# Aggregation loop regrouped: narrower node windows, and the relation products and window additions done once per half round of four groups

A Trainium2 kernel in raw Bass, reviewed for correctness before it was run.

## The reference

~~~python
import numpy as np
import jax
import jax.numpy as jnp
def _softmax(x, axis=-1):
    return jax.nn.softmax(x, axis=axis)
def _gelu(x):
    return jax.nn.gelu(x, approximate=True)
def _silu(x):
    return jax.nn.silu(x)
def _sigmoid(x):
    return jax.nn.sigmoid(x)
def _layernorm(x, axis=-1, eps=1e-05):
    m = jnp.mean(x, axis=axis, keepdims=True)
    v = jnp.var(x, axis=axis, keepdims=True)
    return (x - m) / jnp.sqrt(v + eps)
def _scatter_add(tgt, idx, src, axis=0):
    return tgt.at[idx].add(src)
def _segment_sum(src, seg, n):
    return jax.ops.segment_sum(src, seg, n)
kernel_name = 'mk_gnn_resnorm_d1_gnn_r8_ba2033'
def setup_inputs(seed: int=0):
    np.random.seed(seed)
    _w = jnp.asarray
    def _rec_inputs():
        import jax
        import jax.numpy as jnp
        _gk = jax.random.key(seed)
        x = -0.000202 + 1 * jax.random.normal(jax.random.fold_in(_gk, 1), (6250, 128), jnp.float32)
        _s = jax.random.randint(jax.random.fold_in(_gk, 2), (100000,), 0, 6250, jnp.int32)
        _d = jax.random.randint(jax.random.fold_in(_gk, 3), (100000,), 0, 6250, jnp.int32)
        _loop = jnp.arange(6250, dtype=jnp.int32)
        src = jnp.concatenate([_s, _d, _loop])
        dst = jnp.concatenate([_d, _s, _loop])
        _o = jnp.argsort(dst, stable=True)
        src = src[_o]
        dst = dst[_o]
        edge_type_8 = jax.random.randint(jax.random.fold_in(_gk, 12), (206250,), 0, 8, jnp.int32)
        return (x, src, dst, edge_type_8)
    x, src, dst, edge_type_8 = _rec_inputs()
    def _L0_gnn_setup():
        import jax, jax.numpy as jnp
        import numpy as np
        N_NODES = 6250
        N_EDGES = 80000
        D_FEAT = 128
        NUM_RELS = 8
        EPS = 0.0
        key = jax.random.key(seed)
        k_feat, k_w, k_et, k_src, k_dst = jax.random.split(key, 5)
        feat = jax.random.normal(k_feat, (N_NODES, D_FEAT), dtype=jnp.float32)
        W = jax.random.normal(k_w, (NUM_RELS, D_FEAT, D_FEAT), dtype=jnp.float32) * 0.05
        etypes = jax.random.randint(k_et, (N_EDGES,), 0, NUM_RELS, dtype=jnp.int32)
        src = jax.random.randint(k_src, (N_EDGES,), 0, N_NODES, dtype=jnp.int32)
        dst = jax.random.randint(k_dst, (N_EDGES,), 0, N_NODES, dtype=jnp.int32)
        return {'feat': feat, 'W': W, 'etypes': etypes, 'src': src, 'dst': dst}
    _L0_gnn_all = _L0_gnn_setup()
    _L0_gnn_in = {k: v for k, v in _L0_gnn_all.items() if k in ('W',)}
    del _L0_gnn_all
    return {'x': x, 'src': src, 'dst': dst, 'edge_type_8': edge_type_8, 'L0_gnn_W': _L0_gnn_in['W']}
def reference(x, src, dst, edge_type_8, L0_gnn_W):
    import jax
    import jax.numpy as jnp
    def _L0_gnn_ref(feat, W, etypes, src, dst):
        import jax, jax.numpy as jnp
        import numpy as np
        N_NODES = 6250
        N_EDGES = 80000
        D_FEAT = 128
        NUM_RELS = 8
        EPS = 0.0
        n_nodes = feat.shape[0]
        num_rels = W.shape[0]
        x = feat[src]
        m = jnp.zeros_like(x)
        for r in range(num_rels):
            mask = (etypes == r)[:, None]
            m = m + jnp.where(mask, x, 0.0) @ W[r]
        neigh = jax.ops.segment_sum(m, dst, num_segments=n_nodes)
        return (1.0 + EPS) * feat + neigh
    x = _layernorm(x + _L0_gnn_ref(x, L0_gnn_W, edge_type_8, src, dst), axis=-1)
    return x
_drawn_inputs = setup_inputs
def setup_inputs(seed=0):
    import zlib
    import numpy as np
    out = dict(_drawn_inputs(seed))
    spreads = {}
    factors = {}
    for name, (base, spread) in spreads.items():
        noise = np.random.default_rng([zlib.crc32(name.encode()), seed]).standard_normal(out[name].shape)
        drawn = base * np.exp(spread * noise) if base else spread * noise
        out[name] = jnp.asarray(drawn.astype(out[name].dtype))
    for name, factor in factors.items():
        out[name] = (out[name] * factor).astype(out[name].dtype)
    return out
~~~

## The kernel before

This version passed the check below.

~~~python
import concourse.bass as bass
from concourse import mybir
from contextlib import ExitStack
FP32 = mybir.dt.float32
I32 = mybir.dt.int32
ALU = mybir.AluOpType
ACT = mybir.ActivationFunctionType
AX = mybir.AxisListType
EPS = 1e-5
P = 128
CH = 4
GE = CH * P
WIN = 32
SLOTS = 8
BANK = 512
PAD_TYPE = 65536
def build(nc, x, src, dst, etype, W, out):
    N, D = x.shape
    E = src.shape[0]
    R = W.shape[0]
    KEYS = WIN * R
    GROUPS = -(-E // GE)
    ROUNDS = GROUPS // SLOTS
    REST = GROUPS - ROUNDS * SLOTS
    BLOCKS = -(-GROUPS // P)
    FULL = E // GE - (BLOCKS - 1) * P
    TAIL = E - (E // GE) * GE
    XT = N // ROUNDS
    assert XT * ROUNDS == N and XT <= P and TAIL > 0 and 0 < REST < SLOTS
    NODE_WINS = -(-N // BANK)
    ACC = NODE_WINS * BANK
    assert ACC >= N + WIN
    TILES = -(-N // P)
    PER = BANK // D
    BATCHES = -(-TILES // PER)
    ctx = ExitStack()
    with ctx:
        def sb(name, shape, dt=FP32):
            return ctx.enter_context(nc.sbuf_tensor(name, shape, dt))
        def ps(name):
            return ctx.enter_context(nc.psum_tensor(name, [P, BANK], FP32))
        def sem(name):
            return ctx.enter_context(nc.semaphore(name))
        src_raw = sb("src_raw", [P, BLOCKS, GE], I32)
        dst_raw = sb("dst_raw", [P, BLOCKS, GE], I32)
        typ_raw = sb("typ_raw", [P, BLOCKS, GE], I32)
        src_f = sb("src_f", [P, BLOCKS, GE])
        dst_f = sb("dst_f", [P, BLOCKS, GE])
        typ_f = sb("typ_f", [P, BLOCKS, GE])
        key_f = sb("key_f", [P, BLOCKS, GE])
        src_t = sb("src_t", [P, BLOCKS * P * CH], I32)
        key_t = sb("key_t", [P, BLOCKS * P * CH])
        typ_t = sb("typ_t", [P, BLOCKS * P * CH])
        dst_t = sb("dst_t", [P, BLOCKS * P * CH])
        bases = sb("bases", [1, GROUPS], I32)
        W_sb = sb("W_sb", [D, R, D])
        iota = sb("iota", [P, R * P])
        pid = sb("pid", [P, 1])
        ident = sb("ident", [P, P])
        ones = sb("ones", [P, 1])
        src_slot = sb("src_slot", [P, SLOTS, CH], I32)
        rows = sb("rows", [P, SLOTS, CH, D])
        onehot = sb("onehot", [P, 2, CH, KEYS])
        z_sb = sb("z_sb", [D, 2, R, WIN])
        acc = sb("acc", [D, ACC])
        x_tile = sb("x_tile", [XT, D])
        stray = sb("stray", [P, BLOCKS * P * CH])
        lowest = sb("lowest", [P, 1])
        highest = sb("highest", [P, 1])
        far = sb("far", [P, 1])
        flag = sb("flag", [1, 1], I32)
        stats = sb("stats", [P, TILES, 6])
        mean_var = sb("mean_var", [P, BATCHES * PER, 2])
        eps = sb("eps", [P, 1])
        std = sb("std", [P, BATCHES * PER])
        rstd = sb("rstd", [P, BATCHES * PER])
        shift = sb("shift", [P, BATCHES * PER])
        y = sb("y", [P, 4, PER, D])
        st_z = sb("st_z", [D, R, P])
        st_msg = sb("st_msg", [P, CH, D])
        st_dst = sb("st_dst", [P, CH])
        st_key1h = key_f[:, 0:2, :].rearrange("p b e -> p (b e)")
        st_dst1h = src_f
        p_iota = ps("p_iota")
        p_turn = [ps("p_turn0"), ps("p_turn1")]
        p_z = [ps("p_z0"), ps("p_z1")]
        p_h = [ps("p_h0"), ps("p_h1")]
        p_x = ps("p_x")
        p_y = [p_turn[0], p_turn[1], p_z[0], p_z[1]]
        src_in = [sem(f"src_in{b}") for b in range(BLOCKS)]
        dst_typ_in = [sem(f"dst_typ_in{b}") for b in range(BLOCKS)]
        bases_in = sem("bases_in")
        w_in = sem("w_in")
        x_in = sem("x_in")
        pads_set = sem("pads_set")
        acc_zero = sem("acc_zero")
        iota_ready = sem("iota_ready")
        iota_in_psum = sem("iota_in_psum")
        ident_ready = sem("ident_ready")
        src_cast = sem("src_cast")
        lists_cast = sem("lists_cast")
        keyed = sem("keyed")
        prep = sem("prep")
        turned = sem("turned")
        turned_out = sem("turned_out")
        landed = [sem(f"landed{s}") for s in range(SLOTS)]
        idx_ready = [sem(f"idx_ready{s}") for s in range(SLOTS)]
        onehot_ready = sem("onehot_ready")
        z_ready = sem("z_ready")
        z_copied = sem("z_copied")
        h_ready = sem("h_ready")
        added = sem("added")
        x_turned = sem("x_turned")
        x_added = sem("x_added")
        far_counted = sem("far_counted")
        far_summed = sem("far_summed")
        flag_ready = sem("flag_ready")
        st_keyed = sem("st_keyed")
        st_idx = sem("st_idx")
        st_landed = sem("st_landed")
        st_onehot = sem("st_onehot")
        st_z_ready = sem("st_z_ready")
        st_z_copied = sem("st_z_copied")
        st_m_ready = sem("st_m_ready")
        st_m_copied = sem("st_m_copied")
        st_dstep = sem("st_dstep")
        st_win = sem("st_win")
        st_sum = sem("st_sum")
        st_added = sem("st_added")
        y_ready = sem("y_ready")
        aggregated = sem("aggregated")
        norm_known = sem("norm_known")
        std_known = sem("std_known")
        rstd_known = sem("rstd_known")
        stats_taken = sem("stats_taken")
        normed = sem("normed")
        stored = [sem(f"stored{i}") for i in range(4)]
        def n_stores(i, upto):
            n = 0
            for b in range(i, upto, 4):
                t0, t1 = b * PER, min(TILES, (b + 1) * PER)
                whole = min(t1, N // P)
                n += (whole > t0) + (whole < t1)
            return n
        def lists(name):
            return {"src": (src, src_raw), "dst": (dst, dst_raw), "typ": (etype, typ_raw)}[name]
        block = ctx.enter_context(nc.Block())
        @block.sync
        def _(sp):
            def load(name, b, done):
                dram, raw = lists(name)
                n = P if b < BLOCKS - 1 else FULL
                e0 = b * P * GE
                sp.dma_start(raw[0:n, b, :], dram[e0:e0 + n * GE].rearrange("(g e) -> g e", e=GE)).then_inc(done, 16)
                if b == BLOCKS - 1:
                    sp.dma_start(raw[n:n + 1, b, 0:TAIL],
                                 dram[e0 + n * GE:E].rearrange("(g e) -> g e", g=1)).then_inc(done, 16)
            load("src", 0, src_in[0])
            load("dst", 0, dst_typ_in[0])
            load("typ", 0, dst_typ_in[0])
            sp.dma_start(bases[0:1, 0:GROUPS - 1],
                         dst[0:(GROUPS - 1) * GE].rearrange("(o g e) -> o g e", o=1, e=GE)[:, :, 0],
                         allow_slow_non_contiguous=True).then_inc(bases_in, 16)
            sp.dma_start(bases[0:1, GROUPS - 1:GROUPS],
                         dst[(GROUPS - 1) * GE:(GROUPS - 1) * GE + 1].rearrange("(o g) -> o g", o=1)).then_inc(bases_in, 16)
            sp.dma_start(W_sb[:, :, :], W.rearrange("r i o -> i r o")).then_inc(w_in, 16)
            sp.dma_start(x_tile[:, :], x[0:XT, :]).then_inc(x_in, 16)
            sp.wait_ge(pads_set, 3)
            for b in range(1, BLOCKS):
                load("src", b, src_in[b])
                load("dst", b, dst_typ_in[b])
                load("typ", b, dst_typ_in[b])
            with sp.Fori(1, ROUNDS) as k:
                sp.wait_ge(x_turned, k)
                sp.dma_start(x_tile[:, :], x[bass.ds(k * XT, XT), :]).then_inc(x_in, 16)
            for b in range(BATCHES):
                t0, t1 = b * PER, min(TILES, (b + 1) * PER)
                whole = min(t1, N // P)
                sp.wait_ge(normed, t1)
                n_dma = 0
                if whole > t0:
                    sp.dma_start(out[t0 * P:whole * P, :].rearrange("(t p) d -> p t d", p=P),
                                 y[:, b % 4, 0:whole - t0, :]).then_inc(stored[b % 4], 16)
                if whole < t1:
                    sp.dma_start(out[whole * P:N, :], y[0:N - whole * P, b % 4, whole - t0, :]).then_inc(stored[b % 4], 16)
            for i in range(4):
                sp.wait_ge(stored[i], 16 * n_stores(i, BATCHES))
        @block.gpsimd
        def _(pool):
            pool.iota(iota[:, :], [[1, R * P]], base=0, channel_multiplier=0,
                      allow_small_or_imprecise_dtypes=True).then_inc(iota_ready, 1)
            pool.iota(pid[:, :], [[1, 1]], base=0, channel_multiplier=1,
                      allow_small_or_imprecise_dtypes=True).then_inc(iota_ready, 1)
            def gather(slot, idx, done):
                for j in range(CH):
                    pool.indirect_dma_start(rows[:, slot, j, :], None, x[:, :],
                                            bass.IndirectOffsetOnAxis(ap=idx[:, j:j + 1], axis=0)).then_inc(done, 16)
            pool.wait_ge(turned_out, 1)
            for s in range(SLOTS):
                gather(s, src_t[:, s * CH:(s + 1) * CH], landed[s])
            with pool.Fori(1, ROUNDS) as k:
                for s in range(SLOTS):
                    pool.wait_ge(turned_out, 1)
                    pool.wait_ge(idx_ready[s], k)
                    gather(s, src_slot[:, s, :], landed[s])
            for s in range(REST):
                pool.wait_ge(idx_ready[s], ROUNDS)
                gather(s, src_slot[:, s, :], landed[s])
            pool.wait_ge(flag_ready, 1)
            with pool.If(pool.value_load(flag[0:1, 0:1]) > 0):
                with pool.Fori(1, GROUPS + 1) as g1:
                    pool.wait_ge(turned_out, 1)
                    pool.wait_ge(st_idx, g1)
                    gather(0, src_slot[:, 0, :], st_landed)
        @block.scalar
        def _(act):
            for b in range(BLOCKS):
                act.wait_ge(src_in[b], 16 if b < BLOCKS - 1 else 32)
                nc.scalar.copy(src_f[:, b, :], src_raw[:, b, :]).then_inc(src_cast, 1)
                for q, table in enumerate((src_t, key_t, typ_t, dst_t)):
                    n = 4 * b + q
                    act.wait_ge(turned, n + 1)
                    nc.scalar.copy(table[:, b * GE:(b + 1) * GE].rearrange("p (g j) -> p g j", j=CH),
                                   p_turn[n % 2][:, :].rearrange("p (j g) -> p g j", j=CH)).then_inc(turned_out, 1)
                    if n == 0:
                        act.wait_ge(iota_ready, 2)
                        nc.scalar.copy(p_iota[:, 0:KEYS], iota[:, 0:KEYS]).then_inc(iota_in_psum, 1)
            def group(k, s, more):
                g = k * SLOTS + s
                first = isinstance(k, int) and k == 0
                act.wait_ge(z_ready, g + 1)
                if not first or s >= 2:
                    act.wait_ge(h_ready, g - 1)
                nc.scalar.copy(z_sb[:, s % 2, :, :],
                               p_z[s % 2][:, 0:KEYS].rearrange("p (d r) -> p r d", r=R)).then_inc(z_copied, 1)
                if more:
                    nc.scalar.copy(src_slot[:, s, :], src_t[:, bass.ds((g + SLOTS) * CH, CH)]).then_inc(idx_ready[s], 1)
            for s in range(SLOTS):
                group(0, s, True)
            with act.Fori(1, ROUNDS - 1) as k:
                for s in range(SLOTS):
                    group(k, s, True)
            for s in range(SLOTS):
                group(ROUNDS - 1, s, s < REST)
            for s in range(REST):
                group(ROUNDS, s, False)
            act.wait_ge(far_summed, 1)
            nc.scalar.copy(flag[0:1, 0:1], p_x[0:1, BANK - 1:BANK]).then_inc(flag_ready, 1)
            act.wait_ge(flag_ready, 1)
            with act.If(act.value_load(flag[0:1, 0:1]) > 0):
                def stray_group(g):
                    first = isinstance(g, int)
                    if not first:
                        act.wait_ge(st_z_ready, g * CH)
                    nc.scalar.copy(src_slot[:, 0, :], src_t[:, bass.ds(g * CH, CH)]).then_inc(st_idx, 1)
                    for j in range(CH):
                        act.wait_ge(st_z_ready, g * CH + (j + 1))
                        for h in range(2):
                            last = nc.scalar.copy(st_z[:, 4 * h:4 * h + 4, :],
                                                  p_turn[h][:, :].rearrange("p (r e) -> p r e", e=P))
                        last.then_inc(st_z_copied, 1)
                        act.wait_ge(st_m_ready, g * CH + (j + 1))
                        nc.scalar.copy(st_msg[:, j, :], p_z[0][:, 0:D]).then_inc(st_m_copied, 1)
                stray_group(0)
                with act.Fori(1, GROUPS) as g:
                    stray_group(g)
            def deviations(b):
                t0, t1 = b * PER, min(TILES, (b + 1) * PER)
                n = min(P, N - t0 * P)
                act.wait_ge(aggregated, t1)
                nc.scalar.activation(std[0:n, t0:t1], mean_var[0:n, t0:t1, 1], ACT.Sqrt,
                                     bias=eps[0:n, 0:1], scale=1.0).then_inc(std_known, 1)
            def normalise(b):
                act.wait_ge(norm_known, b + 1)
                if b >= 4:
                    act.wait_ge(stored[b % 4], 16 * n_stores(b % 4, b))
                for i in range(min(PER, TILES - b * PER)):
                    t = b * PER + i
                    n = min(P, N - t * P)
                    nc.scalar.activation(y[0:n, b % 4, i, :], p_y[b % 4][0:n, i * D:(i + 1) * D], ACT.Identity,
                                         bias=shift[0:n, t:t + 1], scale=rstd[0:n, t:t + 1]).then_inc(normed, 1)
            for b in range(BATCHES):
                deviations(b)
                if b >= 1:
                    normalise(b - 1)
            normalise(BATCHES - 1)
        @block.vector
        def _(dve):
            last = BLOCKS - 1
            nc.vector.memset(src_raw[:, last, :], 0).then_inc(pads_set, 1)
            nc.vector.memset(dst_raw[:, last, :], 0).then_inc(pads_set, 1)
            nc.vector.memset(typ_raw[:, last, :], PAD_TYPE).then_inc(pads_set, 1)
            nc.vector.memset(ones[:, :], 1.0).then_inc(acc_zero, 1)
            nc.vector.memset(eps[:, :], EPS).then_inc(acc_zero, 1)
            dve.wait_ge(iota_ready, 2)
            nc.vector.tensor_scalar(ident[:, :], iota[:, 0:P], pid[:, 0:1], None, ALU.is_equal).then_inc(ident_ready, 1)
            for b in range(BLOCKS):
                dve.wait_ge(dst_typ_in[b], 32 if b < last else 64)
                nc.vector.tensor_copy(dst_f[:, b, :], dst_raw[:, b, :]).then_inc(lists_cast, 1)
                nc.vector.tensor_copy(typ_f[:, b, :], typ_raw[:, b, :]).then_inc(lists_cast, 1)
                dve.wait_ge(lists_cast, 2 * b + 2)
                nc.vector.tensor_scalar(key_f[:, b, :], dst_f[:, b, :], dst_f[:, b, 0:1], float(R),
                                        ALU.subtract, ALU.mult).then_inc(prep, 1)
                dve.wait_ge(prep, b + 1)
                nc.vector.tensor_tensor(key_f[:, b, :], key_f[:, b, :], typ_f[:, b, :], ALU.add).then_inc(keyed, 1)
                if b == 0:
                    nc.vector.memset(acc[:, :], 0.0).then_inc(acc_zero, 1)
            dve.wait_ge(acc_zero, 3)
            dve.wait_ge(iota_in_psum, 1)
            def build_onehot(g, s):
                kt = key_t[:, bass.ds(g * CH, CH)]
                nc.vector.tensor_tensor(onehot[:, s % 2, :, :],
                                        p_iota[:, 0:KEYS].unsqueeze(1).to_broadcast([P, CH, KEYS]),
                                        kt.unsqueeze(2).to_broadcast([P, CH, KEYS]), ALU.is_equal).then_inc(onehot_ready, 1)
            def add_window(g, s, waits_own):
                base = dve.value_load(bases[0:1, bass.ds(g, 1)], min_val=0, max_val=N - 1)
                if waits_own:
                    dve.wait_ge(added, g)
                dve.wait_ge(h_ready, g + 1)
                window = acc[:, bass.ds(base, WIN)]
                nc.vector.tensor_tensor(window, window, p_h[s % 2][:, 0:WIN], ALU.add).then_inc(added, 1)
            def group(k, s):
                g = k * SLOTS + s
                early = isinstance(k, int) and k == 0 and s < 2
                if not early:
                    dve.wait_ge(z_ready, g - 1)
                build_onehot(g, s)
                if not early:
                    add_window(g - 2, s, not (isinstance(k, int) and k == 0 and s == 2))
            def add_residual(k):
                dve.wait_ge(x_turned, k + 1)
                dve.wait_ge(added, (k + 1) * SLOTS - 2)
                nodes = acc[:, bass.ds(k * XT, XT)]
                nc.vector.scalar_tensor_tensor(nodes, p_x[:, 0:XT], 2.0, nodes, ALU.mult, ALU.add).then_inc(x_added, 1)
                dve.wait_ge(x_added, k + 1)
            dve.wait_ge(turned_out, 2)
            dve.wait_ge(bases_in, 32)
            for s in range(SLOTS):
                group(0, s)
            add_residual(0)
            dve.wait_ge(turned_out, 4 * BLOCKS)
            nc.vector.scalar_tensor_tensor(stray[:, :], key_t[:, :], float(PAD_TYPE - R * N), key_t[:, :],
                                           ALU.is_lt, ALU.mult).then_inc(prep, 1)
            nc.vector.tensor_reduce(lowest[:, :], key_t[:, :], AX.X, ALU.min).then_inc(prep, 1)
            dve.wait_ge(prep, BLOCKS + 2)
            nc.vector.tensor_reduce(highest[:, :], stray[:, :], AX.X, ALU.max).then_inc(prep, 1)
            nc.vector.tensor_scalar(far[:, :], lowest[:, :], 0.0, None, ALU.is_lt).then_inc(prep, 1)
            dve.wait_ge(prep, BLOCKS + 4)
            nc.vector.scalar_tensor_tensor(far[:, :], highest[:, :], float(KEYS), far[:, :],
                                           ALU.is_ge, ALU.add).then_inc(far_counted, 1)
            with dve.Fori(1, ROUNDS) as k:
                for s in range(SLOTS):
                    group(k, s)
                add_residual(k)
            for s in range(REST):
                group(ROUNDS, s)
            for g in range(GROUPS - 2, GROUPS):
                add_window(g, g % SLOTS, True)
            dve.wait_ge(added, GROUPS)
            dve.wait_ge(flag_ready, 1)
            with dve.If(dve.value_load(flag[0:1, 0:1]) > 0):
                nc.vector.tensor_scalar(stray[:, :], key_t[:, :], 0.0, None, ALU.is_lt).then_inc(st_keyed, 1)
                nc.vector.tensor_scalar(typ_t[:, :], typ_t[:, :], float(P), pid[:, 0:1], ALU.mult, ALU.add).then_inc(st_keyed, 1)
                dve.wait_ge(st_keyed, 2)
                nc.vector.scalar_tensor_tensor(stray[:, :], key_t[:, :], float(KEYS), stray[:, :],
                                               ALU.is_ge, ALU.add).then_inc(st_keyed, 1)
                nc.vector.tensor_scalar(typ_t[:, :], typ_t[:, :], 1.0, None, ALU.add).then_inc(st_keyed, 1)
                dve.wait_ge(st_keyed, 4)
                nc.vector.tensor_tensor(stray[:, :], stray[:, :], typ_t[:, :], ALU.mult).then_inc(st_keyed, 1)
                dve.wait_ge(st_keyed, 5)
                nc.vector.tensor_scalar(stray[:, :], stray[:, :], -1.0, None, ALU.add).then_inc(st_keyed, 1)
                dve.wait_ge(st_keyed, 6)
                def stray_group(g):
                    first = isinstance(g, int)
                    for j in range(CH):
                        if not (first and j == 0):
                            dve.wait_ge(st_z_ready, g * CH + j)
                        nc.vector.tensor_tensor(st_key1h, iota[:, :],
                                                stray[:, bass.ds(g * CH + j, 1)].to_broadcast([P, R * P]),
                                                ALU.is_equal).then_inc(st_onehot, 1)
                    if not first:
                        dve.wait_ge(st_added, g * NODE_WINS)
                    if not first:
                        dve.wait_ge(st_dstep, g * NODE_WINS)
                    nc.vector.tensor_copy(st_dst[:, :], dst_t[:, bass.ds(g * CH, CH)]).then_inc(st_keyed, 1)
                    with dve.Fori(0, NODE_WINS) as w:
                        n = g * NODE_WINS + w
                        dve.wait_ge(st_keyed, g + 7)
                        nc.vector.tensor_tensor(st_dst1h[:, :, :],
                                                iota[:, 0:BANK].unsqueeze(1).to_broadcast([P, CH, BANK]),
                                                st_dst[:, :].unsqueeze(2).to_broadcast([P, CH, BANK]),
                                                ALU.is_equal).then_inc(st_win, 1)
                        dve.wait_ge(st_win, n + 1)
                        nc.vector.tensor_scalar(st_dst[:, :], st_dst[:, :], float(-BANK), None,
                                                ALU.add).then_inc(st_dstep, 1)
                        dve.wait_ge(st_dstep, n + 1)
                        dve.wait_ge(st_sum, n + 1)
                        nodes = acc[:, bass.ds(w * BANK, BANK)]
                        nc.vector.tensor_tensor(nodes, nodes, p_z[1][:, :], ALU.add).then_inc(st_added, 1)
                stray_group(0)
                with dve.Fori(1, GROUPS) as g:
                    stray_group(g)
                dve.wait_ge(st_added, GROUPS * NODE_WINS)
            def take_stats(b):
                tiles = range(b * PER, min(TILES, (b + 1) * PER))
                dve.wait_ge(y_ready, b + 1)
                for i, t in enumerate(tiles):
                    n = min(P, N - t * P)
                    nc.vector.bn_stats(stats[0:n, t, :], p_y[b % 4][0:n, i * D:(i + 1) * D]).then_inc(stats_taken, 1)
                for i, t in enumerate(tiles):
                    n = min(P, N - t * P)
                    dve.wait_ge(stats_taken, t + 1)
                    nc.vector.bn_aggr(mean_var[0:n, t, :], stats[0:n, t, :]).then_inc(aggregated, 1)
            def finish(b):
                t0, t1 = b * PER, min(TILES, (b + 1) * PER)
                n = min(P, N - t0 * P)
                dve.wait_ge(std_known, b + 1)
                nc.vector.reciprocal(rstd[0:n, t0:t1], std[0:n, t0:t1]).then_inc(rstd_known, 1)
                dve.wait_ge(rstd_known, b + 1)
                nc.vector.scalar_tensor_tensor(shift[0:n, t0:t1], mean_var[0:n, t0:t1, 0], -1.0, rstd[0:n, t0:t1],
                                               ALU.mult, ALU.mult).then_inc(norm_known, 1)
            for b in range(BATCHES):
                take_stats(b)
                if b >= 1:
                    finish(b - 1)
            finish(BATCHES - 1)
        @block.tensor
        def _(pe):
            pe.wait_ge(ident_ready, 1)
            for b in range(BLOCKS):
                for q, listed in enumerate((src_f, key_f, typ_f, dst_f)):
                    n = 4 * b + q
                    if q == 0:
                        pe.wait_ge(src_cast, b + 1)
                    if q == 1:
                        pe.wait_ge(keyed, b + 1)
                    if n >= 2:
                        pe.wait_ge(turned_out, n - 1)
                    for j in range(CH):
                        last = nc.tensor.transpose(p_turn[n % 2][:, j * P:(j + 1) * P], listed[:, b, j * P:(j + 1) * P],
                                                   ident[:, :])
                    last.then_inc(turned, 1)
            def sums(k, s):
                g = k * SLOTS + s
                pe.wait_ge(landed[s], (k + 1) * (16 * CH))
                pe.wait_ge(onehot_ready, g + 1)
                for j in range(CH):
                    last = nc.tensor.matmul(p_z[s % 2][:, 0:KEYS], rows[:, s, j, :], onehot[:, s % 2, j, :],
                                            start=(j == 0), stop=(j == CH - 1))
                last.then_inc(z_ready, 1)
            def products(g, s, banks_used):
                pe.wait_ge(z_copied, g + 1)
                if banks_used:
                    pe.wait_ge(added, g - 1)
                for r in range(R):
                    last = nc.tensor.matmul(p_h[s % 2][:, 0:WIN], W_sb[:, r, :], z_sb[:, s % 2, r, :],
                                            start=(r == 0), stop=(r == R - 1))
                last.then_inc(h_ready, 1)
            def turn_x(k):
                pe.wait_ge(x_in, (k + 1) * 16)
                if not isinstance(k, int):
                    pe.wait_ge(x_added, k)
                nc.tensor.transpose(p_x[:, 0:XT], x_tile[:, :], ident[0:XT, 0:XT]).then_inc(x_turned, 1)
            pe.wait_ge(w_in, 16)
            for s in range(SLOTS):
                sums(0, s)
                if s >= 1:
                    products(s - 1, s - 1, s - 1 >= 2)
            turn_x(0)
            with pe.Fori(1, ROUNDS) as k:
                for s in range(SLOTS):
                    sums(k, s)
                    products(k * SLOTS + (s - 1), (s - 1) % SLOTS, True)
                turn_x(k)
            for s in range(REST):
                sums(ROUNDS, s)
                products(ROUNDS * SLOTS + s - 1, (s - 1) % SLOTS, True)
            products(GROUPS - 1, REST - 1, True)
            pe.wait_ge(far_counted, 1)
            pe.wait_ge(x_added, ROUNDS)
            nc.tensor.matmul(p_x[0:1, BANK - 1:BANK], far[:, :], ones[:, :], start=True, stop=True).then_inc(far_summed, 1)
            pe.wait_ge(flag_ready, 1)
            with pe.If(pe.value_load(flag[0:1, 0:1]) > 0):
                def stray_group(g):
                    pe.wait_ge(st_landed, (g + 1) * (16 * CH))
                    for j in range(CH):
                        pe.wait_ge(st_onehot, g * CH + (j + 1))
                        for h in range(2):
                            last = nc.tensor.matmul(p_turn[h][:, :], rows[:, 0, j, :], st_key1h[:, h * BANK:(h + 1) * BANK],
                                                    start=True, stop=True)
                        last.then_inc(st_z_ready, 1)
                        pe.wait_ge(st_z_copied, g * CH + (j + 1))
                        if j >= 1:
                            pe.wait_ge(st_m_copied, g * CH + j)
                        for r in range(R):
                            last = nc.tensor.matmul(p_z[0][:, 0:D], st_z[:, r, :], W_sb[:, r, :],
                                                    start=(r == 0), stop=(r == R - 1))
                        last.then_inc(st_m_ready, 1)
                    with pe.Fori(0, NODE_WINS) as w:
                        pe.wait_ge(st_m_copied, (g + 1) * CH)
                        pe.wait_ge(st_win, g * NODE_WINS + w + 1)
                        for j in range(CH):
                            last = nc.tensor.matmul(p_z[1][:, :], st_msg[:, j, :], st_dst1h[:, j, :],
                                                    start=(j == 0), stop=(j == CH - 1))
                        last.then_inc(st_sum, 1)
                stray_group(0)
                with pe.Fori(1, GROUPS) as g:
                    stray_group(g)
                pe.wait_ge(st_added, GROUPS * NODE_WINS)
            pe.wait_ge(added, GROUPS)
            for b in range(BATCHES):
                if b >= 4:
                    pe.wait_ge(normed, (b - 3) * PER)
                for i in range(min(PER, TILES - b * PER)):
                    t = b * PER + i
                    n = min(P, N - t * P)
                    last = nc.tensor.transpose(p_y[b % 4][0:n, i * D:(i + 1) * D], acc[:, t * P:t * P + n], ident[:, :])
                last.then_inc(y_ready, 1)
def kernel(x, src, dst, edge_type_8, L0_gnn_W):
    import numpy as np
    import concourse.bacc as bacc
    from concourse.bass_utils import run_bass_kernel_spmd
    nc = bacc.Bacc("TRN2", target_bir_lowering=False, num_devices=1)
    arrays, args = {}, []
    for name, a in (("x", x), ("src", src), ("dst", dst), ("edge_type", edge_type_8), ("W", L0_gnn_W)):
        a = np.ascontiguousarray(a)
        arrays[f"in_{name}"] = a
        args.append(nc.dram_tensor(f"in_{name}", a.shape, mybir.dt.from_np(a.dtype), kind="ExternalInput").ap())
    args.append(nc.dram_tensor("out_0", arrays["in_x"].shape, FP32, kind="ExternalOutput").ap())
    build(nc, *args)
    return run_bass_kernel_spmd(nc, [arrays], core_ids=[0]).results[0]["out_0"]
~~~

## The change

Each group of 512 sorted edges now uses a 24-node window instead of 32, so the one-hot build and the sums matmul stream 192 columns instead of 256. Four groups' z results are packed side by side in `z_sb`, so the eight relation matmuls run once per half round on 96 columns instead of once per group on 32. The one-hot buffer grows to four slots, and the DVE adds windows two half rounds behind the sums, so PE, ACT and DVE overlap more. The residual step and the far-edge fallback are kept, and the residual step is moved to fit the new order.

~~~diff
--- before.py
+++ after.py
@@ -9,10 +9,11 @@
 EPS = 1e-5
 P = 128
 CH = 4
 GE = CH * P
-WIN = 32
+WIN = 24
 SLOTS = 8
+HALF = SLOTS // 2
 BANK = 512
 PAD_TYPE = 65536
 def build(nc, x, src, dst, etype, W, out):
     N, D = x.shape
@@ -59,10 +60,10 @@
         ident = sb("ident", [P, P])
         ones = sb("ones", [P, 1])
         src_slot = sb("src_slot", [P, SLOTS, CH], I32)
         rows = sb("rows", [P, SLOTS, CH, D])
-        onehot = sb("onehot", [P, 2, CH, KEYS])
-        z_sb = sb("z_sb", [D, 2, R, WIN])
+        onehot = sb("onehot", [P, HALF, CH, KEYS])
+        z_sb = sb("z_sb", [D, 2, R, HALF, WIN])
         acc = sb("acc", [D, ACC])
         x_tile = sb("x_tile", [XT, D])
         stray = sb("stray", [P, BLOCKS * P * CH])
         lowest = sb("lowest", [P, 1])
@@ -226,13 +227,13 @@
                         act.wait_ge(iota_ready, 2)
                         nc.scalar.copy(p_iota[:, 0:KEYS], iota[:, 0:KEYS]).then_inc(iota_in_psum, 1)
             def group(k, s, more):
                 g = k * SLOTS + s
-                first = isinstance(k, int) and k == 0
+                half = s // HALF
                 act.wait_ge(z_ready, g + 1)
-                if not first or s >= 2:
-                    act.wait_ge(h_ready, g - 1)
-                nc.scalar.copy(z_sb[:, s % 2, :, :],
+                if s % HALF == 0 and not (isinstance(k, int) and k == 0):
+                    act.wait_ge(h_ready, 2 * k + half - 1)
+                nc.scalar.copy(z_sb[:, half, :, s % HALF, :],
                                p_z[s % 2][:, 0:KEYS].rearrange("p (d r) -> p r d", r=R)).then_inc(z_copied, 1)
                 if more:
                     nc.scalar.copy(src_slot[:, s, :], src_t[:, bass.ds((g + SLOTS) * CH, CH)]).then_inc(idx_ready[s], 1)
             for s in range(SLOTS):
@@ -308,36 +309,39 @@
             dve.wait_ge(acc_zero, 3)
             dve.wait_ge(iota_in_psum, 1)
             def build_onehot(g, s):
                 kt = key_t[:, bass.ds(g * CH, CH)]
-                nc.vector.tensor_tensor(onehot[:, s % 2, :, :],
+                nc.vector.tensor_tensor(onehot[:, s % HALF, :, :],
                                         p_iota[:, 0:KEYS].unsqueeze(1).to_broadcast([P, CH, KEYS]),
                                         kt.unsqueeze(2).to_broadcast([P, CH, KEYS]), ALU.is_equal).then_inc(onehot_ready, 1)
-            def add_window(g, s, waits_own):
-                base = dve.value_load(bases[0:1, bass.ds(g, 1)], min_val=0, max_val=N - 1)
-                if waits_own:
-                    dve.wait_ge(added, g)
-                dve.wait_ge(h_ready, g + 1)
-                window = acc[:, bass.ds(base, WIN)]
-                nc.vector.tensor_tensor(window, window, p_h[s % 2][:, 0:WIN], ALU.add).then_inc(added, 1)
-            def group(k, s):
-                g = k * SLOTS + s
-                early = isinstance(k, int) and k == 0 and s < 2
-                if not early:
-                    dve.wait_ge(z_ready, g - 1)
-                build_onehot(g, s)
-                if not early:
-                    add_window(g - 2, s, not (isinstance(k, int) and k == 0 and s == 2))
+            def add_windows(h, half, n, first=False):
+                for i in range(n):
+                    g = h * HALF + i
+                    base = dve.value_load(bases[0:1, bass.ds(g, 1)], min_val=0, max_val=N - 1)
+                    if not (first and i == 0):
+                        dve.wait_ge(added, g)
+                    dve.wait_ge(h_ready, h + 1)
+                    window = acc[:, bass.ds(base, WIN)]
+                    nc.vector.tensor_tensor(window, window, p_h[half][:, i * WIN:(i + 1) * WIN], ALU.add).then_inc(added, 1)
+            def half_round(k, half, n=HALF):
+                for s in range(half * HALF, half * HALF + n):
+                    g = k * SLOTS + s
+                    if not (isinstance(k, int) and g < HALF):
+                        dve.wait_ge(z_ready, g - (HALF - 1))
+                    build_onehot(g, s)
+                if not (isinstance(k, int) and k == 0):
+                    add_windows(2 * k + half - 2, half, HALF, isinstance(k, int) and k == 1 and half == 0)
             def add_residual(k):
                 dve.wait_ge(x_turned, k + 1)
-                dve.wait_ge(added, (k + 1) * SLOTS - 2)
+                if not (isinstance(k, int) and k == 0):
+                    dve.wait_ge(added, k * SLOTS)
                 nodes = acc[:, bass.ds(k * XT, XT)]
                 nc.vector.scalar_tensor_tensor(nodes, p_x[:, 0:XT], 2.0, nodes, ALU.mult, ALU.add).then_inc(x_added, 1)
                 dve.wait_ge(x_added, k + 1)
             dve.wait_ge(turned_out, 2)
             dve.wait_ge(bases_in, 32)
-            for s in range(SLOTS):
-                group(0, s)
+            half_round(0, 0)
+            half_round(0, 1)
             add_residual(0)
             dve.wait_ge(turned_out, 4 * BLOCKS)
             nc.vector.scalar_tensor_tensor(stray[:, :], key_t[:, :], float(PAD_TYPE - R * N), key_t[:, :],
                                            ALU.is_lt, ALU.mult).then_inc(prep, 1)
@@ -347,16 +351,18 @@
             nc.vector.tensor_scalar(far[:, :], lowest[:, :], 0.0, None, ALU.is_lt).then_inc(prep, 1)
             dve.wait_ge(prep, BLOCKS + 4)
             nc.vector.scalar_tensor_tensor(far[:, :], highest[:, :], float(KEYS), far[:, :],
                                            ALU.is_ge, ALU.add).then_inc(far_counted, 1)
-            with dve.Fori(1, ROUNDS) as k:
-                for s in range(SLOTS):
-                    group(k, s)
+            half_round(1, 0)
+            half_round(1, 1)
+            add_residual(1)
+            with dve.Fori(2, ROUNDS) as k:
+                half_round(k, 0)
+                half_round(k, 1)
                 add_residual(k)
-            for s in range(REST):
-                group(ROUNDS, s)
-            for g in range(GROUPS - 2, GROUPS):
-                add_window(g, g % SLOTS, True)
+            half_round(ROUNDS, 0, REST)
+            add_windows(2 * ROUNDS - 1, 1, HALF)
+            add_windows(2 * ROUNDS, 0, REST)
             dve.wait_ge(added, GROUPS)
             dve.wait_ge(flag_ready, 1)
             with dve.If(dve.value_load(flag[0:1, 0:1]) > 0):
                 nc.vector.tensor_scalar(stray[:, :], key_t[:, :], 0.0, None, ALU.is_lt).then_inc(st_keyed, 1)
@@ -443,40 +449,45 @@
             def sums(k, s):
                 g = k * SLOTS + s
                 pe.wait_ge(landed[s], (k + 1) * (16 * CH))
                 pe.wait_ge(onehot_ready, g + 1)
+                if not (isinstance(k, int) and g < 2):
+                    pe.wait_ge(z_copied, g - 1)
                 for j in range(CH):
-                    last = nc.tensor.matmul(p_z[s % 2][:, 0:KEYS], rows[:, s, j, :], onehot[:, s % 2, j, :],
+                    last = nc.tensor.matmul(p_z[s % 2][:, 0:KEYS], rows[:, s, j, :], onehot[:, s % HALF, j, :],
                                             start=(j == 0), stop=(j == CH - 1))
                 last.then_inc(z_ready, 1)
-            def products(g, s, banks_used):
-                pe.wait_ge(z_copied, g + 1)
-                if banks_used:
-                    pe.wait_ge(added, g - 1)
+            def products(h, half, n=HALF):
+                pe.wait_ge(z_copied, h * HALF + n)
+                if not (isinstance(h, int) and h < 2):
+                    pe.wait_ge(added, (h - 1) * HALF)
                 for r in range(R):
-                    last = nc.tensor.matmul(p_h[s % 2][:, 0:WIN], W_sb[:, r, :], z_sb[:, s % 2, r, :],
+                    last = nc.tensor.matmul(p_h[half][:, 0:n * WIN], W_sb[:, r, :],
+                                            z_sb[:, half, r, 0:n, :].rearrange("p i d -> p (i d)"),
                                             start=(r == 0), stop=(r == R - 1))
                 last.then_inc(h_ready, 1)
             def turn_x(k):
                 pe.wait_ge(x_in, (k + 1) * 16)
                 if not isinstance(k, int):
                     pe.wait_ge(x_added, k)
                 nc.tensor.transpose(p_x[:, 0:XT], x_tile[:, :], ident[0:XT, 0:XT]).then_inc(x_turned, 1)
+            def round_(k):
+                for s in range(HALF):
+                    sums(k, s)
+                if not (isinstance(k, int) and k == 0):
+                    products(2 * k - 1, 1)
+                turn_x(k)
+                for s in range(HALF, SLOTS):
+                    sums(k, s)
+                products(2 * k, 0)
             pe.wait_ge(w_in, 16)
-            for s in range(SLOTS):
-                sums(0, s)
-                if s >= 1:
-                    products(s - 1, s - 1, s - 1 >= 2)
-            turn_x(0)
+            round_(0)
             with pe.Fori(1, ROUNDS) as k:
-                for s in range(SLOTS):
-                    sums(k, s)
-                    products(k * SLOTS + (s - 1), (s - 1) % SLOTS, True)
-                turn_x(k)
+                round_(k)
             for s in range(REST):
                 sums(ROUNDS, s)
-                products(ROUNDS * SLOTS + s - 1, (s - 1) % SLOTS, True)
-            products(GROUPS - 1, REST - 1, True)
+            products(2 * ROUNDS - 1, 1)
+            products(2 * ROUNDS, 0, REST)
             pe.wait_ge(far_counted, 1)
             pe.wait_ge(x_added, ROUNDS)
             nc.tensor.matmul(p_x[0:1, BANK - 1:BANK], far[:, :], ones[:, :], start=True, stop=True).then_inc(far_summed, 1)
             pe.wait_ge(flag_ready, 1)
~~~

## The check

The check is the build for the chip, then a run in the instruction-level simulator with its race detector on. The run must end, and the outputs must be finite and agree with the reference within bounds. The ways it can end:

A. it passes
B. a data race: two accesses to the same memory (SBUF, PSUM or DRAM) that nothing orders, a PSUM bank conflict among them
C. a semaphore race: a wait that different increments can meet, or an increment or clear that is not ordered with a wait and can change what the wait sees
D. deadlock or hang: instructions wait on each other for ever, whether the build finds the cycle, the simulator stops, or the run times out
E. NaN or inf turns up in an output or on the way
F. wrong values: finite, but they differ from the reference by more than the check allows
G. a read of memory that was never written or still holds another tile's data, or an access out of bounds
H. the build refuses the kernel: no space, an operand or instruction that the hardware rules do not allow, or a check of the builder such as low-precision accumulation
I. the chip stops the program with an error

## The review, before the run

Constants: GROUPS = 403, ROUNDS = 50, REST = 3, BLOCKS = 4, KEYS = 192. Half round h = 2k + half covers groups 4h to 4h+3.

**`p_z` banks.** `sums` no longer alternates with a product that waits for the copy. It now carries `pe.wait_ge(z_copied, g - 1)`. Group g overwrites the bank of group g-2, whose copy brings `z_copied` to g-1, so the wait is exact. Groups 0 and 1 have no earlier user.

**`z_sb`.** ACT overwrites half h after products(h-2), which is `h_ready` ≥ h-1. The code waits for `2 * k + half - 1` at the first slot of each half, and the other three slots follow in program order. PE reads after `pe.wait_ge(z_copied, h * HALF + n)`. For the tail that is 400 + 3 = 403, the full ACT count. Slot writes interleave at stride 96, but their bytes are disjoint.

**`p_h`.** products(h) needs the windows of h-2, so `added` ≥ 4(h-1), as written. In the loop at k = 1 products(1) waits on a register value of 0. That is harmless because `p_h[1]` is unused until then. DVE reads after `h_ready` ≥ h+1. The tail product writes 72 columns and three windows are read.

**`onehot`.** Slot s % 4 is reused after `z_ready` ≥ g-3, when sums(g-4) is done.

**`acc`.** Every window waits for `added` ≥ g except the very first. That one follows the `acc_zero` wait and `add_residual(0)`, which ends on `x_added`. `add_residual(k)` waits for `added` ≥ 8k, exactly the windows issued by then (h ≤ 2k-1). Additions remain serial on DVE.

**Deadlock, one round.**
- sums(k,0..3) need one-hots that DVE builds at the start of `half_round(k, 0)`. ACT's first slot needs `h_ready` ≥ 2k-1, given by products(2k-2) at the end of the previous round.
- products(2k-1) need `added` ≥ 8k-8, reached in half_round(k-1, 1).
- turn_x(k) needs `x_added` ≥ k, which DVE issues before this round's one-hots.
- sums(k,4..7) need one-hots built after windows of 2k-2, whose `h_ready` ≥ 2k-1 is already met. ACT needs `h_ready` ≥ 2k, from products(2k-1), earlier in PE order.
- products(2k) need `added` ≥ 8k-4, from half_round(k, 0).
- `add_residual(k)` needs turn_x(k), which PE issues before sums(k,4).

Nothing waits on a later instruction.

**Tail.** half_round(50, 0, 3) builds groups 400 to 402 and adds h = 98, so `added` = 396. products(99) need 392 and products(100) need 396. Windows of 99 and 100 then bring `added` to 403 = GROUPS. `h_ready` ends at 101. Residuals run for 0, 1 and 2 to 49, fifty in all.

**Gathers.** `rows` and `src_slot` still recycle through `z_ready` and `idx_ready`, with unchanged counts.

**Window width.** Mean degree is 33, so 512 edges span about 16 nodes. Passing 24 would need about 23 full nodes to hold under 511 edges against a mean of 759 and a deviation near 27. The far test uses `KEYS`, so its threshold moves too. Pad keys are at least 15544, outside the one-hot and above the 15536 cut-off.

**Shapes and space.** `z_sb[:, half, r, 0:n, :]` is contiguous and merges to n*24 columns. ACT writes [128, 8, 24] on both sides. The largest window end is 6273, below 6656. SBUF totals about 187 KB per partition, below the roughly 208 KiB the Trainium skill's SBUF page gives as usable. PSUM still has eight tensors of one bank each.

**Final phase.** `p_z` is reused as `p_y` after PE has seen `z_copied` = 403. `p_x` is reused after `x_added` = 50.

**Least trust.** The register expressions deserve the least: `2 * k` puts the integer on the left, a form the old code did not use, and the loop contains the zero-valued wait. Both look legal.

Chances: A 89%, B 3%, C 1%, D 2%, E 0.5%, F 1.5%, G 0.5%, H 2%, I 0.5%.

Forecast: A.

## The result

The version passed the check.

## Which parts matter

Each of these was run through the same check:

- the change without its part at lines 447 to 478 (from `for j in range(CH):`) of the kernel before: was refused by the build ("AssertionError: matmul output free dimension mismatch: expected 96 (rhs free dimension), but got 24 /   line 536, in kernel: build(nc, *args) /   line 433, in build: @block.tensor")

## Why

The change swaps a per-group exchange for a per-half-round one. It holds because every reuse distance that moved had its wait restated to match, and `p_z`, whose distance stayed at two groups, got an explicit wait for the order it had lost.

**`p_z` between PE and ACT.** In the old code `products(s - 1)` waited for `z_copied` between two `sums`, and that ordered the bank reuse as a side effect. Four `sums` now run in a row, so the order has to be stated: `pe.wait_ge(z_copied, g - 1)`. Bank s % 2 was last used by group g-2, whose copy raises `z_copied` to g-1. Without that line, nothing in the run of four would order a matmul's write after ACT's read of the same bank (not run).

**`z_sb` between ACT and PE.** ACT enters half h = 2k + half with `act.wait_ge(h_ready, 2 * k + half - 1)`, which means products(h-2) is done. A wait one higher would hang (not run). At the first slot of round k, ACT would stand before the copy of group 8k and wait for `h_ready` 2k, which products(2k-1) raises. PE places products(2k-1) after sums(k, 2). That `sums` waits for `z_copied` at 8k+1, which is the copy ACT has not made. The wait as written asks only for products(2k-2), the last step of the previous PE round.

**`p_h` between PE and DVE.** products(h) overwrites the bank of h-2 after `pe.wait_ge(added, (h - 1) * HALF)`, which counts every window up to h-2. DVE reads after `dve.wait_ge(h_ready, h + 1)`. At products(100) a count lower by `HALF` would let PE write over sums that DVE had not yet added (not run). In earlier halves PE has by then also waited for the one-hots of half h+1, which DVE builds after the windows of h-2, so there this wait is not the only thing that orders the reuse. For h = 1 the loop waits on 0, which the build and the run accepted. The Trainium skill's PSUM page says that the matmul flagged as first clears the written bits of its whole bank in the quadrants it writes. That is safe here because each bank holds only one open accumulation at a time, 96 columns wide or 72 at the tail.

**`onehot`.** Four slots are reused after `z_ready` reaches g-3, so sums(g-4) has read its slot.

**`acc`.** DVE is now two half rounds behind. `add_residual(k)` therefore waits for `added` at `k * SLOTS`, where the old wait was `(k + 1) * SLOTS - 2`. The old number would ask for windows that DVE adds only later in its own program, so the engine would wait on itself (not run). Round 1 is peeled so that the very first window can skip its own-count wait. It comes after `add_residual(0)`, which ends on `x_added`.

**Tail.** The last calls add windows for h = 98, 99 and 100. That takes `added` to 396, 400 and 403, and 403 is `GROUPS`. The last product waits for `z_copied` at 400 + 3, the full ACT count. Residuals run for 0, for 1 and for 2 to 49, which is fifty.

**Values.** The copy writes slot s % 4 of each relation's block, the product reads the slots side by side as `(i d)`, and the window add takes `i * WIN` onward. All three use the same order of group and node.

The one run with a part left out kept the old PE code and was refused: "matmul output free dimension mismatch: expected 96 (rhs free dimension), but got 24". It shows that the PE part and the new `z_sb` shape belong together. It stopped before any execution, so it tests none of the waits above. What supports them is the full version's pass with the race detector on, together with the counts.

The evidence does not settle whether the far-edge fallback still works with the 24-node threshold. By the degree estimate no group spans 24 nodes, so that branch is probably not entered. The flag's value is not shown.

## On a chip

The pass shows order and values in the simulator; it does not show whether the regrouped loop is faster on a chip, and nothing shown settles that. The gathers' waits ask for the full count of 64 per slot and round, which agrees with the Trainium skill's page on DMA, where only a full count means that the data has landed.

## The review in hindsight

The forecast was right. The deciding step was to treat each reused buffer as a distance and a count: g-1 for `p_z`, h-1 for `z_sb`, 4(h-1) for `p_h`, g-3 for `onehot`, 8k for the residual. The review then walked one round across PE, ACT and DVE in code order and found that no wait looked forward. It also carried the counts to the tail, 396 to 403, where a partial half is easiest to get wrong.

The place it named as least trusted, `2 * k` and the wait on a register value of 0, proved harmless: the build and the run accepted both.

One gap is real. The review used the degree estimate to show that 24 nodes are enough, and noted that the far test's threshold moves. It did not draw the consequence that the fallback then probably never runs, so a pass says little about that branch. This does not affect the forecast.

## What to carry to other kernels

When work done per item is batched over several items, look for orderings that the old interleaving gave as a side effect, and check that each one is now an explicit wait. Recompute every wait from the new reuse distance, then walk one whole round across all engines in code order to see that no wait needs something issued later. Carry the counts through the partial batch at the end. A changed buffer shape and its consumer must move together: here the build caught the mismatch, but a build refusal tells nothing about the waits.
